# A change to a kernel

A Trainium2 kernel in Tile. Each change is traced through the code before it is run; then its result is given, and at the end why.

## The inputs

The reference program's inputs, by name, type and shape:

~~~text
r_batch_user: int32 [16384, 69]
r_batch_label: int32 [16384, 1]
L0_rec_emb: float32 [100001, 96]
L0_rec_W1: float32 [384, 64]
L0_rec_b1: float32 [64]
L0_rec_a1: float32 [64]
L0_rec_W2: float32 [64, 16]
L0_rec_b2: float32 [16]
L0_rec_W3: float32 [16, 1]
L0_rec_b3: float32 [1]
L0_rec_Wf1: float32 [1056, 200]
L0_rec_bf1: float32 [200]
L0_rec_af1: float32 [200]
L0_rec_Wf2: float32 [200, 80]
L0_rec_bf2: float32 [80]
L0_rec_af2: float32 [80]
L0_rec_Wf3: float32 [80, 1]
L0_rec_bf3: float32 [1]
L0_rec_window: float32 [10, 69]
~~~

## The kernel

This version passes the check below.

~~~python
from contextlib import ExitStack
import numpy as np
import concourse.bass as bass
import concourse.tile as tile
from concourse import mybir
from concourse._compat import with_exitstack
from concourse.masks import make_identity
F32 = mybir.dt.float32
BF16 = mybir.dt.bfloat16
I32 = mybir.dt.int32
AF = mybir.ActivationFunctionType
ALU = mybir.AluOpType
PSUM = bass.MemoryType.PSUM
P = 128
B, F, E, G = 16384, 69, 96, 10
ITEM_NUM = 100000
H1, H2 = 64, 16
D1, D2 = 200, 80
DH = D1 // 2
BLK = 128
NT = BLK * F // P
NBLK = B // BLK
NB = 8
NIT = NBLK // NB
NS = 9
S_DICE = float(1.0 / np.sqrt(1.0 + 1e-9))
S_BN = float(1.0 / np.sqrt(1.0 + 1e-5))
CHUNKS = [list(range(4 * k, 4 * k + 4)) for k in range(16)] + [[64, 65, 66], [67, 68]]
NCH = len(CHUNKS)
S0 = [min(c[0] * P // F, BLK - NS) for c in CHUNKS]
GROUPS = [(0, 43), (43, 86), (86, 128)]
def first_sample(t):
    return t * P // F
def last_sample(t):
    return (t * P + P - 1) // F
def sample_rows():
    rows = np.zeros((NS, BLK * F), np.float32)
    for ch, s0 in zip(CHUNKS, S0):
        at = np.arange(ch[0] * P, (ch[-1] + 1) * P)
        rows[at // F - s0, at] = 1.0
    return rows
def tile_samples():
    at = np.arange(BLK * F)
    n = at // F - (at // P * P) // F
    return np.eye(3, dtype=np.float32)[n].reshape(NT, P, 3).transpose(1, 0, 2).copy()
@with_exitstack
def rec_kernel(
    ctx: ExitStack,
    tc: tile.TileContext,
    idx: bass.AP,
    emb: bass.AP,
    W1: bass.AP,
    b1: bass.AP,
    a1: bass.AP,
    W2T: bass.AP,
    b2: bass.AP,
    W3: bass.AP,
    b3: bass.AP,
    Wf1: bass.AP,
    bf1: bass.AP,
    af1: bass.AP,
    Wf2: bass.AP,
    bf2: bass.AP,
    af2: bass.AP,
    Wf3: bass.AP,
    bf3: bass.AP,
    wtok: bass.AP,
    rows: bass.AP,
    tsamp: bass.AP,
    out: bass.AP,
):
    nc = tc.nc
    const = ctx.enter_context(tc.tile_pool(name="const", bufs=1))
    ident = const.tile([P, P], F32, name="ident")
    make_identity(nc, ident)
    w1 = const.tile([E, 4, H1], F32, name="w1")
    nc.sync.dma_start(out=w1, in_=W1.rearrange("(k e) h -> e k h", e=E))
    Cq = const.tile([E, H1], F32, name="Cq")
    nc.vector.tensor_add(Cq, w1[:, 0, :], w1[:, 2, :])
    Wp = w1[:, 3, :]
    caug = [const.tile([E + NS, NCH, H1], F32, name=f"caug{i}") for i in range(2)]
    A = const.tile([E, H1], F32, name="A")
    nc.vector.tensor_sub(A, w1[:, 1, :], w1[:, 2, :])
    for c in caug:
        nc.vector.tensor_copy(c[0:E], A.rearrange("e (o h) -> e o h", o=1).to_broadcast([E, NCH, H1]))
    b1r = const.tile([E + NS, 1, H1], F32, name="b1r")
    nc.sync.dma_start(
        out=b1r[E : E + NS], in_=b1.rearrange("(o q h) -> o q h", o=1, q=1).to_broadcast([NS, 1, H1])
    )
    uT = []
    for k, ch in enumerate(CHUNKS):
        n = len(ch) * P
        t = const.tile([E + NS, n], F32, name=f"uT{k}")
        nc.sync.dma_start(out=t[E : E + NS, :], in_=rows[:, ch[0] * P : ch[0] * P + n])
        uT.append(t)
    def column(ap, name, n, copies=1):
        t = const.tile([n * copies, 1], F32, name=name)
        for i in range(copies):
            nc.sync.dma_start(out=t[i * n : (i + 1) * n, :], in_=ap.rearrange("(n o) -> n o", o=1))
        return t
    def one_minus(t, name):
        r = const.tile(list(t.shape), F32, name=name)
        nc.vector.tensor_scalar(r, t, -1.0, 1.0, ALU.mult, ALU.add)
        return r
    a1c = column(a1, "a1c", H1, 2)
    na1c = one_minus(a1c, "na1c")
    w2t = const.tile([H2, 2, H1], F32, name="w2t")
    for i in range(2):
        nc.sync.dma_start(out=w2t[:, i, :], in_=W2T)
    w3 = const.tile([H2, 1], F32, name="w3")
    nc.sync.dma_start(out=w3, in_=W3)
    b2c = column(b2, "b2c", H2)
    b3r = const.tile([P, 1], F32, name="b3r")
    nc.sync.dma_start(out=b3r, in_=b3.rearrange("(o n) -> o n", o=1).to_broadcast([P, 1]))
    b2m = const.tile([H2, P], F32, name="b2m")
    nc.vector.tensor_copy(b2m, b2c.to_broadcast([H2, P]))
    v2 = const.tile([P, 2], F32, name="v2")
    nc.vector.memset(v2, 0.0)
    bb = const.tile([P, 1], F32, name="bb")
    R = const.tile([P, NT, 3 * G], F32, name="R")
    wf1 = const.tile([E, G + 1, D1], F32, name="wf1")
    nc.scalar.dma_start(out=wf1, in_=Wf1.rearrange("(k e) n -> e k n", e=E))
    wf2 = const.tile([DH, 2, D2], F32, name="wf2")
    nc.scalar.dma_start(out=wf2, in_=Wf2.rearrange("(k e) n -> e k n", e=DH))
    wf3 = const.tile([D2, 1], F32, name="wf3")
    nc.scalar.dma_start(out=wf3, in_=Wf3)
    bf1c = [column(bf1[i * DH : (i + 1) * DH], f"bf1c{i}", DH) for i in range(2)]
    af1c = [column(af1[i * DH : (i + 1) * DH], f"af1c{i}", DH) for i in range(2)]
    bf2c = column(bf2, "bf2c", D2)
    af2c = column(af2, "af2c", D2)
    bf3c = column(bf3, "bf3c", 1)
    naf1c = [one_minus(t, f"naf1c{i}") for i, t in enumerate(af1c)]
    naf2c = one_minus(af2c, "naf2c")
    sbf1 = []
    for i in range(2):
        t = const.tile([DH, 1], F32, name=f"sbf1_{i}")
        nc.vector.tensor_scalar_mul(t, bf1c[i], S_BN)
        sbf1.append(t)
    sbf2 = const.tile([D2, 1], F32, name="sbf2")
    nc.vector.tensor_scalar_mul(sbf2, bf2c, S_BN)
    zrow = const.tile([1, 512], BF16, name="zrow")
    nc.vector.memset(zrow, 0.0)
    with tc.tile_pool(name="prep", bufs=1) as prep, tc.tile_pool(name="prep_ps", bufs=1, space=PSUM) as pps:
        wt = prep.tile([P, NT, 1, G], F32, name="wt")
        nc.scalar.dma_start(out=wt.rearrange("p t o g -> p t (o g)"), in_=wtok)
        ts = prep.tile([P, NT, 3, 1], F32, name="ts")
        nc.scalar.dma_start(out=ts.rearrange("p t k o -> p t (k o)"), in_=tsamp)
        nc.vector.tensor_tensor(
            R.rearrange("p t (k g) -> p t k g", k=3),
            wt.to_broadcast([P, NT, 3, G]),
            ts.to_broadcast([P, NT, 3, G]),
            ALU.mult,
        )
        pv = pps.tile([P, 1], F32, name="pv")
        nc.tensor.matmul(pv, w2t.rearrange("a i h -> a (i h)"), w3, start=True, stop=True)
        for i in range(2):
            nc.vector.tensor_copy(v2[i * H1 : (i + 1) * H1, i : i + 1], pv[i * H1 : (i + 1) * H1, :])
        pb = pps.tile([P, 1], F32, name="pb")
        nc.tensor.matmul(pb, b2m, w3, start=True, stop=True)
        nc.vector.tensor_add(bb, pb, b3r)
    ipool = ctx.enter_context(tc.tile_pool(name="ipool", bufs=1))
    upool = ctx.enter_context(tc.tile_pool(name="upool", bufs=10))
    bpool = ctx.enter_context(tc.tile_pool(name="bpool", bufs=2))
    cpool = ctx.enter_context(tc.tile_pool(name="cpool", bufs=3))
    ps_tr = ctx.enter_context(tc.tile_pool(name="ps_tr", bufs=2, space=PSUM))
    ps_h = ctx.enter_context(tc.tile_pool(name="ps_h", bufs=2, space=PSUM))
    ps_acc = ctx.enter_context(tc.tile_pool(name="ps_acc", bufs=2, space=PSUM))
    ps_m = ctx.enter_context(tc.tile_pool(name="ps_m", bufs=2, space=PSUM))
    def gather(dst, index):
        nc.gpsimd.indirect_dma_start(
            out=dst,
            out_offset=None,
            in_=emb,
            in_offset=bass.IndirectOffsetOnAxis(ap=index, axis=0),
        )
    def block_head(bi, ids):
        q = bpool.tile([P, E], F32, tag="q", name=f"q{bi}")
        gather(q, ids[:, NB * NT + bi : NB * NT + bi + 1])
        pq = ps_m.tile([E, BLK], F32, tag="m", name=f"pq{bi}")
        nc.tensor.transpose(pq, q, ident)
        qT = bpool.tile([E, BLK], F32, tag="qT", name=f"qT{bi}")
        nc.vector.tensor_copy(qT, pq)
        per = 6
        for k0 in range(0, NCH, per):
            pc = ps_m.tile([P, per, H1], F32, tag="m", name=f"pc{bi}_{k0}")
            for k in range(per):
                s0 = S0[k0 + k]
                nc.tensor.matmul(pc[E : E + NS, k, :], qT[:, s0 : s0 + NS], Cq, start=True, stop=True)
            nc.vector.tensor_tensor(
                caug[bi % 2][E : E + NS, k0 : k0 + per, :],
                pc[E : E + NS],
                b1r[E : E + NS].to_broadcast([NS, per, H1]),
                ALU.add,
            )
        return qT
    def times_q(dst, src, t0, n, qT):
        at = 0
        while at < n:
            s, r = divmod(t0 + at, F)
            if r == 0 and n - at >= F:
                m = (n - at) // F
                nc.vector.tensor_tensor(
                    dst[:, at : at + m * F].rearrange("e (m f) -> e m f", f=F),
                    src[:, at : at + m * F].rearrange("e (m f) -> e m f", f=F),
                    qT[:, s : s + m].rearrange("e (m o) -> e m o", o=1).to_broadcast([E, m, F]),
                    ALU.mult,
                )
                at += m * F
            else:
                m = min(F - r, n - at)
                nc.vector.tensor_tensor(
                    dst[:, at : at + m],
                    src[:, at : at + m],
                    qT[:, s : s + 1].to_broadcast([E, m]),
                    ALU.mult,
                )
                at += m
    def pair_part1(bi, pr, ids, qT):
        name = f"{bi}_{pr}"
        u = upool.tile([P, 8, E], F32, tag="u", name=f"u{name}")
        ph = ps_h.tile([P, 512], F32, tag="h", name=f"ph{name}")
        sizes = []
        for j in range(2):
            k = 2 * pr + j
            ch = CHUNKS[k]
            n = len(ch) * P
            sizes.append(n)
            ptr = ps_tr.tile([E, 512], F32, tag="tr", name=f"ptr{name}_{j}")
            for i, t in enumerate(ch):
                gather(u[:, 4 * j + i, :], ids[:, bi * NT + t : bi * NT + t + 1])
                nc.tensor.transpose(ptr[:, i * P : (i + 1) * P], u[:, 4 * j + i, :], ident)
            nc.scalar.copy(uT[k][0:E, :], ptr[:, 0:n])
            quT = cpool.tile([E, 512], F32, tag="quT", name=f"quT{name}_{j}")
            times_q(quT, uT[k][0:E, :], ch[0] * P, n, qT)
            o = ph[j * H1 : (j + 1) * H1, 0:n]
            nc.tensor.matmul(o, caug[bi % 2][:, k, :], uT[k], start=True, stop=False)
            nc.tensor.matmul(o, Wp, quT[:, 0:n], start=False, stop=True)
        y = cpool.tile([P, 512], F32, tag="y", name=f"y{name}")
        g = cpool.tile([P, 512], F32, tag="g", name=f"g{name}")
        if sizes[0] == sizes[1]:
            parts = [(0, P, sizes[0])]
        else:
            parts = [(0, H1, sizes[0]), (H1, P, sizes[1])]
        for lo, hi, n in parts:
            gs = g[lo:hi, 0:n]
            nc.scalar.activation(gs, ph[lo:hi, 0:n], AF.Sigmoid, scale=S_DICE)
            nc.scalar.activation(gs, gs, AF.Identity, bias=a1c[lo:hi], scale=na1c[lo:hi])
            nc.vector.tensor_mul(y[lo:hi, 0:n], ph[lo:hi, 0:n], gs)
        return u, y
    def pair_part2(bi, pr, mask, u, y, acc):
        name = f"{bi}_{pr}"
        chs = CHUNKS[2 * pr], CHUNKS[2 * pr + 1]
        patt = ps_m.tile([P, 2, 4], F32, tag="m", name=f"patt{name}")
        for i in range(len(chs[0])):
            cols = slice(i * P, (i + 1) * P)
            if i < len(chs[1]):
                nc.tensor.matmul(patt[:, :, i], y[:, cols], v2, start=True, stop=True)
            else:
                nc.tensor.matmul(patt[:, 0, i : i + 1], y[0:H1, cols], v2[0:H1, 0:1], start=True, stop=True)
        w = cpool.tile([P, 2, 4], F32, tag="w", name=f"w{name}")
        rw = cpool.tile([P, 2, 4, 3 * G], F32, tag="rw", name=f"rw{name}")
        full = len(chs[0]) == len(chs[1]) == 4
        for lo, hi in [(0, 2)] if full else [(0, 1), (1, 2)]:
            t0, nt = chs[lo][0], sum(len(c) for c in chs[lo:hi])
            m = nt // (hi - lo)
            ws = w[:, lo:hi, 0:m]
            nc.vector.scalar_tensor_tensor(
                ws,
                patt[:, lo:hi, 0:m],
                bb,
                mask[:, bi * NT + t0 : bi * NT + t0 + nt].rearrange("p (j i) -> p j i", i=m),
                ALU.add,
                ALU.mult,
            )
            nc.vector.tensor_tensor(
                rw[:, lo:hi, 0:m, :],
                R[:, t0 : t0 + nt, :].rearrange("p (j i) g -> p j i g", i=m),
                ws.rearrange("p j (i o) -> p j i o", o=1).to_broadcast([P, hi - lo, m, 3 * G]),
                ALU.mult,
            )
        for j in range(2):
            for i, t in enumerate(chs[j]):
                lo, hi = first_sample(t), last_sample(t) + 1
                for gi, (a, b) in enumerate(GROUPS):
                    x, z = max(lo, a), min(hi, b)
                    if x >= z:
                        continue
                    if gi not in acc:
                        acc[gi] = ps_acc.tile([E, 512], F32, tag="acc", name=f"acc{bi}_{gi}")
                        nc.tensor.matmul(
                            acc[gi][:, 0 : (b - a) * G], zrow[:, 0:E], zrow[:, 0 : (b - a) * G], start=True, stop=False
                        )
                    last = z == b and t == ((b * F - 1) // P)
                    nc.tensor.matmul(
                        acc[gi][:, (x - a) * G : (z - a) * G],
                        u[:, 4 * j + i, :],
                        rw[:, j, i, (x - lo) * G : (z - lo) * G],
                        start=False,
                        stop=last,
                    )
                    if last:
                        nc.vector.tensor_copy(
                            acc["pooled"][:, :, a:b].rearrange("e g s -> e s g"),
                            acc[gi][:, 0 : (b - a) * G].rearrange("e (s g) -> e s g", g=G),
                        )
    def top_net(bi, pooled, qT, res):
        x1 = bpool.tile([DH, 2, BLK], F32, tag="x1", name=f"x1_{bi}")
        g1 = bpool.tile([DH, 2, BLK], F32, tag="g1", name=f"g1_{bi}")
        p1 = ps_m.tile([DH, 2, BLK], F32, tag="m", name=f"p1_{bi}")
        for i in range(2):
            for k in range(G + 1):
                nc.tensor.matmul(
                    p1[:, i, :],
                    wf1[:, k, i * DH : (i + 1) * DH],
                    pooled[:, k, :] if k < G else qT,
                    start=(k == 0),
                    stop=(k == G),
                )
        for i in range(2):
            nc.vector.tensor_scalar(x1[:, i, :], p1[:, i, :], S_BN, sbf1[i], ALU.mult, ALU.add)
        nc.scalar.activation(g1, x1, AF.Sigmoid, scale=S_DICE)
        for i in range(2):
            nc.scalar.activation(g1[:, i, :], g1[:, i, :], AF.Identity, bias=af1c[i], scale=naf1c[i])
        nc.vector.tensor_mul(x1, x1, g1)
        x2 = bpool.tile([D2, BLK], F32, tag="x2", name=f"x2_{bi}")
        g2 = bpool.tile([D2, BLK], F32, tag="g2", name=f"g2_{bi}")
        p2 = ps_m.tile([D2, BLK], F32, tag="m", name=f"p2_{bi}")
        for i in range(2):
            nc.tensor.matmul(p2, wf2[:, i, :], x1[:, i, :], start=(i == 0), stop=(i == 1))
        nc.vector.tensor_scalar(x2, p2, S_BN, sbf2, ALU.mult, ALU.add)
        nc.scalar.activation(g2, x2, AF.Sigmoid, scale=S_DICE)
        nc.scalar.activation(g2, g2, AF.Identity, bias=af2c, scale=naf2c)
        nc.vector.tensor_mul(x2, x2, g2)
        p3 = ps_m.tile([1, BLK], F32, tag="m", name=f"p3_{bi}")
        nc.tensor.matmul(p3, wf3, x2, start=True, stop=True)
        nc.vector.tensor_scalar(res[:, bi * BLK : (bi + 1) * BLK], p3, bf3c, None, ALU.add)
    out_v = out.rearrange("(n b) o -> n (o b)", n=NIT)
    with tc.For_i(0, NIT, 1) as it:
        ids = ipool.tile([P, NB * (NT + 1)], I32, name="ids")
        nc.sync.dma_start(out=ids, in_=idx[bass.ds(it, 1)].rearrange("o p n -> (o p) n"))
        mask = ipool.tile([P, NB * NT], F32, name="mask")
        nc.vector.tensor_scalar(mask, ids[:, 0 : NB * NT], float(ITEM_NUM), None, ALU.is_lt)
        res = ipool.tile([1, NB * BLK], F32, name="res")
        def finish(pend):
            bi, pr, u, y, acc, qT = pend
            pair_part2(bi, pr, mask, u, y, acc)
            if pr == NCH // 2 - 1:
                top_net(bi, acc["pooled"], qT, res)
        pend = None
        for bi in range(NB):
            qT = block_head(bi, ids)
            acc = {"pooled": bpool.tile([E, G, BLK], F32, tag="pooled", name=f"pooled{bi}")}
            for pr in range(NCH // 2):
                u, y = pair_part1(bi, pr, ids, qT)
                if pend is not None:
                    finish(pend)
                pend = (bi, pr, u, y, acc, qT)
        finish(pend)
        nc.sync.dma_start(out=out_v[bass.ds(it, 1)], in_=res)
def kernel(**inputs):
    import concourse.bacc as bacc
    from concourse.bass_utils import run_bass_kernel_spmd
    x = {k.removeprefix("L0_rec_").removeprefix("r_"): np.asarray(v) for k, v in inputs.items()}
    tokens = x["batch_user"].reshape(NIT, NB, NT, P).transpose(0, 3, 1, 2).reshape(NIT, P, NB * NT)
    labels = x["batch_label"].reshape(NIT, NB, BLK).transpose(0, 2, 1)
    arrays = {
        "idx": np.concatenate([tokens, labels], axis=2),
        "emb": x["emb"],
        "W1": x["W1"],
        "b1": x["b1"],
        "a1": x["a1"],
        "W2T": x["W2"].T,
        "b2": x["b2"],
        "W3": x["W3"],
        "b3": x["b3"],
        "Wf1": x["Wf1"],
        "bf1": x["bf1"],
        "af1": x["af1"],
        "Wf2": x["Wf2"],
        "bf2": x["bf2"],
        "af2": x["af2"],
        "Wf3": x["Wf3"],
        "bf3": x["bf3"],
        "wtok": np.tile(x["window"].T, (BLK, 1)).reshape(NT, P, G).transpose(1, 0, 2),
        "rows": sample_rows(),
        "tsamp": tile_samples(),
    }
    arrays = {f"in_{k}": np.ascontiguousarray(v) for k, v in arrays.items()}
    nc = bacc.Bacc("TRN2", target_bir_lowering=False, num_devices=1)
    args = [
        nc.dram_tensor(k, v.shape, mybir.dt.from_np(v.dtype), kind="ExternalInput").ap() for k, v in arrays.items()
    ]
    out = nc.dram_tensor("out_0", (B, 1), F32, kind="ExternalOutput").ap()
    with tile.TileContext(nc) as tc:
        rec_kernel(tc, *args, out)
    r = run_bass_kernel_spmd(nc, [arrays], core_ids=[0])
    return r.results[0]["out_0"]
~~~

## The check

Each version is built for the chip and then run in the instruction-level simulator with its race detector on. The run must end, and the outputs must be finite and agree with the reference within bounds. A version can fail by a data race, a semaphore race, a deadlock, NaN or inf, wrong values, a read of memory that it has not written, or a refusal by the build. The simulator fills memory that was never written with NaN and refuses most reads of bytes that still belong to an earlier tile. Tile gives a tile its slot at its first write; tiles of one tag take their slots in the order in which the code first writes them, while other ready work may be reordered; a deadlock over slots is found when the kernel is built.

## Change 1, to the kernel above

~~~diff
--- before.py
+++ after.py
@@ -22,23 +22,21 @@
 NBLK = B // BLK
 NB = 8
 NIT = NBLK // NB
-NS = 9
 S_DICE = float(1.0 / np.sqrt(1.0 + 1e-9))
 S_BN = float(1.0 / np.sqrt(1.0 + 1e-5))
 CHUNKS = [list(range(4 * k, 4 * k + 4)) for k in range(16)] + [[64, 65, 66], [67, 68]]
 NCH = len(CHUNKS)
-S0 = [min(c[0] * P // F, BLK - NS) for c in CHUNKS]
+NPR = NCH // 2
+NCOL = NB * (NT + 1)
+BUILD = {3: (0, 22), 4: (22, 43), 5: (43, 64), 6: (64, 85), 7: (85, 106), 8: (106, 128)}
 GROUPS = [(0, 43), (43, 86), (86, 128)]
 def first_sample(t):
     return t * P // F
 def last_sample(t):
     return (t * P + P - 1) // F
-def sample_rows():
-    rows = np.zeros((NS, BLK * F), np.float32)
-    for ch, s0 in zip(CHUNKS, S0):
-        at = np.arange(ch[0] * P, (ch[-1] + 1) * P)
-        rows[at // F - s0, at] = 1.0
-    return rows
+def pieces(k):
+    t0, t1 = CHUNKS[k][0] * P, (CHUNKS[k][-1] + 1) * P
+    return [(n, max(n * F, t0) - t0, min(n * F + F, t1) - t0) for n in range(t0 // F, (t1 - 1) // F + 1)]
 def tile_samples():
     at = np.arange(BLK * F)
     n = at // F - (at // P * P) // F
@@ -65,7 +63,6 @@
     Wf3: bass.AP,
     bf3: bass.AP,
     wtok: bass.AP,
-    rows: bass.AP,
     tsamp: bass.AP,
     out: bass.AP,
 ):
@@ -77,22 +74,16 @@
     nc.sync.dma_start(out=w1, in_=W1.rearrange("(k e) h -> e k h", e=E))
     Cq = const.tile([E, H1], F32, name="Cq")
     nc.vector.tensor_add(Cq, w1[:, 0, :], w1[:, 2, :])
-    Wp = w1[:, 3, :]
-    caug = [const.tile([E + NS, NCH, H1], F32, name=f"caug{i}") for i in range(2)]
-    A = const.tile([E, H1], F32, name="A")
-    nc.vector.tensor_sub(A, w1[:, 1, :], w1[:, 2, :])
-    for c in caug:
-        nc.vector.tensor_copy(c[0:E], A.rearrange("e (o h) -> e o h", o=1).to_broadcast([E, NCH, H1]))
-    b1r = const.tile([E + NS, 1, H1], F32, name="b1r")
-    nc.sync.dma_start(
-        out=b1r[E : E + NS], in_=b1.rearrange("(o q h) -> o q h", o=1, q=1).to_broadcast([NS, 1, H1])
-    )
-    uT = []
-    for k, ch in enumerate(CHUNKS):
-        n = len(ch) * P
-        t = const.tile([E + NS, n], F32, name=f"uT{k}")
-        nc.sync.dma_start(out=t[E : E + NS, :], in_=rows[:, ch[0] * P : ch[0] * P + n])
-        uT.append(t)
+    Wp = w1[:, 3:4, :]
+    A = const.tile([E, 1, H1], F32, name="A")
+    nc.vector.tensor_sub(A[:, 0, :], w1[:, 1, :], w1[:, 2, :])
+    b1b = const.tile([BLK, H1], F32, name="b1b")
+    nc.sync.dma_start(out=b1b, in_=b1.rearrange("(o h) -> o h", o=1).to_broadcast([BLK, H1]))
+    uTs = []
+    for i in range(4):
+        t = const.tile([E + 1, 1024], F32, name=f"uT{i}")
+        nc.vector.memset(t[E : E + 1, :], 1.0)
+        uTs.append(t)
     def column(ap, name, n, copies=1):
         t = const.tile([n * copies, 1], F32, name=name)
         for i in range(copies):
@@ -158,10 +149,12 @@
         pb = pps.tile([P, 1], F32, name="pb")
         nc.tensor.matmul(pb, b2m, w3, start=True, stop=True)
         nc.vector.tensor_add(bb, pb, b3r)
-    ipool = ctx.enter_context(tc.tile_pool(name="ipool", bufs=1))
+    ipool = ctx.enter_context(tc.tile_pool(name="ipool", bufs=2))
     upool = ctx.enter_context(tc.tile_pool(name="upool", bufs=10))
     bpool = ctx.enter_context(tc.tile_pool(name="bpool", bufs=2))
+    qpool = ctx.enter_context(tc.tile_pool(name="qpool", bufs=3))
     cpool = ctx.enter_context(tc.tile_pool(name="cpool", bufs=3))
+    dpool = ctx.enter_context(tc.tile_pool(name="dpool", bufs=2, space=bass.MemoryType.DRAM))
     ps_tr = ctx.enter_context(tc.tile_pool(name="ps_tr", bufs=2, space=PSUM))
     ps_h = ctx.enter_context(tc.tile_pool(name="ps_h", bufs=2, space=PSUM))
     ps_acc = ctx.enter_context(tc.tile_pool(name="ps_acc", bufs=2, space=PSUM))
@@ -173,70 +166,62 @@
             in_=emb,
             in_offset=bass.IndirectOffsetOnAxis(ap=index, axis=0),
         )
-    def block_head(bi, ids):
-        q = bpool.tile([P, E], F32, tag="q", name=f"q{bi}")
+    def block_head(n, ids):
+        bi = n % NB
+        q = bpool.tile([P, E], F32, tag="q", name=f"q{n}")
         gather(q, ids[:, NB * NT + bi : NB * NT + bi + 1])
-        pq = ps_m.tile([E, BLK], F32, tag="m", name=f"pq{bi}")
+        pq = ps_m.tile([E, BLK], F32, tag="m", name=f"pq{n}")
         nc.tensor.transpose(pq, q, ident)
-        qT = bpool.tile([E, BLK], F32, tag="qT", name=f"qT{bi}")
+        qT = qpool.tile([E, BLK], F32, tag="qT", name=f"qT{n}")
         nc.vector.tensor_copy(qT, pq)
-        per = 6
-        for k0 in range(0, NCH, per):
-            pc = ps_m.tile([P, per, H1], F32, tag="m", name=f"pc{bi}_{k0}")
-            for k in range(per):
-                s0 = S0[k0 + k]
-                nc.tensor.matmul(pc[E : E + NS, k, :], qT[:, s0 : s0 + NS], Cq, start=True, stop=True)
-            nc.vector.tensor_tensor(
-                caug[bi % 2][E : E + NS, k0 : k0 + per, :],
-                pc[E : E + NS],
-                b1r[E : E + NS].to_broadcast([NS, per, H1]),
-                ALU.add,
-            )
-        return qT
-    def times_q(dst, src, t0, n, qT):
-        at = 0
-        while at < n:
-            s, r = divmod(t0 + at, F)
-            if r == 0 and n - at >= F:
-                m = (n - at) // F
-                nc.vector.tensor_tensor(
-                    dst[:, at : at + m * F].rearrange("e (m f) -> e m f", f=F),
-                    src[:, at : at + m * F].rearrange("e (m f) -> e m f", f=F),
-                    qT[:, s : s + m].rearrange("e (m o) -> e m o", o=1).to_broadcast([E, m, F]),
-                    ALU.mult,
-                )
-                at += m * F
-            else:
-                m = min(F - r, n - at)
-                nc.vector.tensor_tensor(
-                    dst[:, at : at + m],
-                    src[:, at : at + m],
-                    qT[:, s : s + 1].to_broadcast([E, m]),
-                    ALU.mult,
-                )
-                at += m
-    def pair_part1(bi, pr, ids, qT):
-        name = f"{bi}_{pr}"
-        u = upool.tile([P, 8, E], F32, tag="u", name=f"u{name}")
-        ph = ps_h.tile([P, 512], F32, tag="h", name=f"ph{name}")
-        sizes = []
+        pc = ps_m.tile([BLK, H1], F32, tag="m", name=f"pc{n}")
+        nc.tensor.matmul(pc, qT, Cq, start=True, stop=True)
+        c = bpool.tile([BLK, H1], F32, tag="c", name=f"c{n}")
+        nc.vector.tensor_add(c, pc, b1b)
+        cd = dpool.tile([BLK, H1], F32, tag="cd", name=f"cd{n}")
+        nc.sync.dma_start(out=cd, in_=c)
+        M = bpool.tile([E + 1, BLK, H1], F32, tag="M", name=f"M{n}")
+        nc.sync.dma_start(out=M[E : E + 1], in_=cd.rearrange("(o n) h -> o n h", o=1))
+        return qT, M
+    def build(qT, M, a, b):
+        m = M[0:E, a:b, :]
+        nc.vector.tensor_tensor(
+            m,
+            Wp.to_broadcast([E, b - a, H1]),
+            qT[:, a:b].rearrange("e (m o) -> e m o", o=1).to_broadcast([E, b - a, H1]),
+            ALU.mult,
+        )
+        nc.vector.tensor_tensor(m, m, A.to_broadcast([E, b - a, H1]), ALU.add)
+    def fetch(i, bi, pr, ids):
+        u = upool.tile([P, 8, E], F32, tag="u", name=f"u{i}")
+        uT = uTs[i % len(uTs)]
         for j in range(2):
-            k = 2 * pr + j
-            ch = CHUNKS[k]
+            ch = CHUNKS[2 * pr + j]
+            ptr = ps_tr.tile([E, 512], F32, tag="tr", name=f"ptr{i}_{j}")
+            for k, t in enumerate(ch):
+                gather(u[:, 4 * j + k, :], ids[:, bi * NT + t : bi * NT + t + 1])
+                nc.tensor.transpose(ptr[:, k * P : (k + 1) * P], u[:, 4 * j + k, :], ident)
             n = len(ch) * P
-            sizes.append(n)
-            ptr = ps_tr.tile([E, 512], F32, tag="tr", name=f"ptr{name}_{j}")
-            for i, t in enumerate(ch):
-                gather(u[:, 4 * j + i, :], ids[:, bi * NT + t : bi * NT + t + 1])
-                nc.tensor.transpose(ptr[:, i * P : (i + 1) * P], u[:, 4 * j + i, :], ident)
-            nc.scalar.copy(uT[k][0:E, :], ptr[:, 0:n])
-            quT = cpool.tile([E, 512], F32, tag="quT", name=f"quT{name}_{j}")
-            times_q(quT, uT[k][0:E, :], ch[0] * P, n, qT)
-            o = ph[j * H1 : (j + 1) * H1, 0:n]
-            nc.tensor.matmul(o, caug[bi % 2][:, k, :], uT[k], start=True, stop=False)
-            nc.tensor.matmul(o, Wp, quT[:, 0:n], start=False, stop=True)
-        y = cpool.tile([P, 512], F32, tag="y", name=f"y{name}")
-        g = cpool.tile([P, 512], F32, tag="g", name=f"g{name}")
+            nc.scalar.copy(uT[0:E, j * 512 : j * 512 + n], ptr[:, 0:n])
+        return u
+    def hidden(i, pr, M):
+        uT = uTs[i % len(uTs)]
+        ph = ps_h.tile([P, 512], F32, tag="h", name=f"ph{i}")
+        both = [pieces(2 * pr), pieces(2 * pr + 1)]
+        for n in range(max(map(len, both))):
+            for j in range(2):
+                if n < len(both[j]):
+                    s, a, b = both[j][n]
+                    nc.tensor.matmul(
+                        ph[j * H1 : (j + 1) * H1, a:b],
+                        M[:, s, :],
+                        uT[:, j * 512 + a : j * 512 + b],
+                        start=True,
+                        stop=True,
+                    )
+        y = cpool.tile([P, 512], F32, tag="y", name=f"y{i}")
+        g = cpool.tile([P, 512], F32, tag="g", name=f"g{i}")
+        sizes = [len(CHUNKS[2 * pr + j]) * P for j in range(2)]
         if sizes[0] == sizes[1]:
             parts = [(0, P, sizes[0])]
         else:
@@ -246,9 +231,8 @@
             nc.scalar.activation(gs, ph[lo:hi, 0:n], AF.Sigmoid, scale=S_DICE)
             nc.scalar.activation(gs, gs, AF.Identity, bias=a1c[lo:hi], scale=na1c[lo:hi])
             nc.vector.tensor_mul(y[lo:hi, 0:n], ph[lo:hi, 0:n], gs)
-        return u, y
-    def pair_part2(bi, pr, mask, u, y, acc):
-        name = f"{bi}_{pr}"
+        return y
+    def attend(name, bi, pr, mask, y):
         chs = CHUNKS[2 * pr], CHUNKS[2 * pr + 1]
         patt = ps_m.tile([P, 2, 4], F32, tag="m", name=f"patt{name}")
         for i in range(len(chs[0])):
@@ -278,6 +262,9 @@
                 ws.rearrange("p j (i o) -> p j i o", o=1).to_broadcast([P, hi - lo, m, 3 * G]),
                 ALU.mult,
             )
+        return rw
+    def pool(name, pr, u, rw, acc):
+        chs = CHUNKS[2 * pr], CHUNKS[2 * pr + 1]
         for j in range(2):
             for i, t in enumerate(chs[j]):
                 lo, hi = first_sample(t), last_sample(t) + 1
@@ -286,7 +273,7 @@
                     if x >= z:
                         continue
                     if gi not in acc:
-                        acc[gi] = ps_acc.tile([E, 512], F32, tag="acc", name=f"acc{bi}_{gi}")
+                        acc[gi] = ps_acc.tile([E, 512], F32, tag="acc", name=f"acc{name}_{gi}")
                         nc.tensor.matmul(
                             acc[gi][:, 0 : (b - a) * G], zrow[:, 0:E], zrow[:, 0 : (b - a) * G], start=True, stop=False
                         )
@@ -335,28 +322,52 @@
         nc.tensor.matmul(p3, wf3, x2, start=True, stop=True)
         nc.vector.tensor_scalar(res[:, bi * BLK : (bi + 1) * BLK], p3, bf3c, None, ALU.add)
     out_v = out.rearrange("(n b) o -> n (o b)", n=NIT)
-    with tc.For_i(0, NIT, 1) as it:
-        ids = ipool.tile([P, NB * (NT + 1)], I32, name="ids")
-        nc.sync.dma_start(out=ids, in_=idx[bass.ds(it, 1)].rearrange("o p n -> (o p) n"))
-        mask = ipool.tile([P, NB * NT], F32, name="mask")
-        nc.vector.tensor_scalar(mask, ids[:, 0 : NB * NT], float(ITEM_NUM), None, ALU.is_lt)
-        res = ipool.tile([1, NB * BLK], F32, name="res")
-        def finish(pend):
-            bi, pr, u, y, acc, qT = pend
-            pair_part2(bi, pr, mask, u, y, acc)
-            if pr == NCH // 2 - 1:
-                top_net(bi, acc["pooled"], qT, res)
-        pend = None
-        for bi in range(NB):
-            qT = block_head(bi, ids)
-            acc = {"pooled": bpool.tile([E, G, BLK], F32, tag="pooled", name=f"pooled{bi}")}
-            for pr in range(NCH // 2):
-                u, y = pair_part1(bi, pr, ids, qT)
-                if pend is not None:
-                    finish(pend)
-                pend = (bi, pr, u, y, acc, qT)
-        finish(pend)
-        nc.sync.dma_start(out=out_v[bass.ds(it, 1)], in_=res)
+    def load_ids(it):
+        ids = ipool.tile([P, NCOL], I32, tag="ids", name=f"ids{it}")
+        nc.sync.dma_start(out=ids, in_=idx[it : it + 1].rearrange("o p n -> (o p) n"))
+        return ids
+    rounds, blocks, steps = {}, {}, []
+    def round_of(n):
+        it = n // NB
+        if it not in rounds:
+            ids = load_ids(it)
+            mask = ipool.tile([P, NB * NT], F32, tag="mask", name=f"mask{it}")
+            nc.vector.tensor_scalar(mask, ids[:, 0 : NB * NT], float(ITEM_NUM), None, ALU.is_lt)
+            rounds[it] = ids, mask, ipool.tile([1, NB * BLK], F32, tag="res", name=f"res{it}")
+        return rounds[it]
+    blocks[0] = block_head(0, round_of(0)[0])
+    for a, b in BUILD.values():
+        build(*blocks[0], a, b)
+    total = NBLK * NPR
+    us, ys, rws, accs = {}, {}, {}, {}
+    for i in range(total + 3):
+        if i < total:
+            n, pr = divmod(i, NPR)
+            if pr == 1 and n + 1 < NBLK:
+                round_of(n + 1)
+            if pr == 2 and n + 1 < NBLK:
+                blocks[n + 1] = block_head(n + 1, round_of(n + 1)[0])
+            if pr in BUILD and n + 1 < NBLK:
+                build(*blocks[n + 1], *BUILD[pr])
+        if 0 <= i - 1 < total:
+            n, pr = divmod(i - 1, NPR)
+            ys[i - 1] = hidden(i - 1, pr, blocks[n][1])
+        if 0 <= i - 2 < total:
+            n, pr = divmod(i - 2, NPR)
+            rws[i - 2] = attend(i - 2, n % NB, pr, round_of(n)[1], ys.pop(i - 2))
+        if 0 <= i - 3 < total:
+            n, pr = divmod(i - 3, NPR)
+            if pr == 0:
+                accs[n] = {"pooled": bpool.tile([E, G, BLK], F32, tag="pooled", name=f"pooled{n}")}
+            pool(n, pr, us.pop(i - 3), rws.pop(i - 3), accs[n])
+            if pr == NPR - 1:
+                res = round_of(n)[2]
+                top_net(n % NB, accs.pop(n)["pooled"], blocks.pop(n)[0], res)
+                if n % NB == NB - 1:
+                    nc.sync.dma_start(out=out_v[n // NB : n // NB + 1], in_=res)
+        if i < total:
+            n, pr = divmod(i, NPR)
+            us[i] = fetch(i, n % NB, pr, round_of(n)[0])
 def kernel(**inputs):
     import concourse.bacc as bacc
     from concourse.bass_utils import run_bass_kernel_spmd
@@ -382,7 +393,6 @@
         "Wf3": x["Wf3"],
         "bf3": x["bf3"],
         "wtok": np.tile(x["window"].T, (BLK, 1)).reshape(NT, P, G).transpose(1, 0, 2),
-        "rows": sample_rows(),
         "tsamp": tile_samples(),
     }
     arrays = {f"in_{k}": np.ascontiguousarray(v) for k, v in arrays.items()}
~~~

### Trace

1. The diff, hunk by hunk.
 - Constants: `NS`, `S0` and `sample_rows` go; `NPR`=9, `NCOL`=560, `BUILD` and `pieces` come.
 - Signature and array dict: `rows` is dropped.
 - Setup: `caug`, `b1r` and the 18 `uT` tiles go; `Wp`/`A` become [96,1,64]; `b1b` [128,64] and four `uTs` [97,1024] come.
 - Pools: `ipool` bufs 1 to 2; new `qpool` (3) and DRAM `dpool` (2).
 - `block_head`: one matmul into `pc`, then `c`, DRAM `cd`, and row 96 of `M` [97,128,64].
 - `times_q` goes; `build` writes `M[0:96]`.
 - `pair_part1` splits into `fetch` and `hidden`; `pair_part2` into `attend` and `pool`.
 - `tc.For_i` becomes a Python loop of 1152+3 steps; `ids`, `mask` and `res` gain tags.

2. Arguments. The signature ends `wtok, tsamp, out`, and the dict ends `"wtok"`, `"tsamp"`. Both drop `rows` from the same position, so positional `*args` still match. No remaining line uses `NS`, `S0` or `caug`. Closed.

3. Algebra of `hidden`. The old sum was A·u + Wp·(q*u) + (q·Cq + b1). Now `M[e,s,h]` = Wp[e,h]*q[e,s] + A[e,h], and row 96 is `c[s,h]` against a ones row of `uT`. The product M[:,s,:]ᵀ·uT gives the same sum. `pc` = qTᵀ·Cq is [128,64], samples on partitions, and `cd.rearrange("(o n) h -> o n h", o=1)` lays sample n at `M[96,n,:]`, which is what the matmul reads. Closed.

4. `pieces`. k=0: t0=0, t1=512; samples 0..7, the last being (7,483,512). k=1: first (7,0,40), since 8*69=552. k=11: t1=6144=89*69+3, so its last piece is (89,509,512), three columns wide. k=17: t0=8576, t1=8832; samples 124..127, first (124,0,49), last (127,187,256). Every column of each chunk is covered once and no piece is empty. Closed.

5. Does repeated `start=True` in one `ph` bank lose data? The Trainium skill's PSUM page states that `first_mm` clears bits over bank × quadrants, not data. Each piece is complete in one matmul and none accumulates afterwards, so a cleared bit costs nothing. The j=0 and j=1 outputs are at partitions 0..63 and 64..127, with K=97 in both. These are column tiles of one row position; the PSUM page allows different column tiles to access disjoint partitions of the same bank, and forbids only different row tiles. No collision.

6. Is every byte read by `hidden` written? The ones row comes from `nc.vector.memset(t[E : E + 1, :], 1.0)` over all 1024 columns, starting on partition 96, a quadrant edge. Rows 0..95 come from `nc.scalar.copy(uT[0:E, j * 512 : j * 512 + n], ...)`. At pr=8, n is 384 then 256, and the pieces stop at 384 and 256. `M[0:96]` is covered by `BUILD`: 0-22-43-64-85-106-128. `M[96]` is covered by one DMA of 8192 floats. Closed.

7. First trips. Block 0 is headed and built before the loop. i=0: only `fetch(0)`. i=1: `round_of(1)` returns round 0; `hidden(0, 0, M0)` uses `uTs[0]` fetched at i=0; then `fetch(1)`. i=2: `block_head(1)`, `hidden(1)`, `attend(0)`, `fetch(2)`. i=3: `build` 0..22 of block 1, then `hidden(2)`, `attend(1)`, `pool(0)` with `accs[0]` made at pr==0, then `fetch(3)`. i=8 builds 106..128. i=10 runs `hidden(9, 0, M1)` after all builds of block 1. Closed.

8. Slots of `M` (2). `M{n+1}` is first written at step 9n+2. The slot's former tile `M{n-1}` is last read by `hidden` of pair 9(n-1)+8, at step 9n, written earlier in program order. Does `qT` suffice with 3? `qT{n+1}` is written at 9n+2; `qT{n-2}` is last read in `top_net(n-2)` at 9(n-1)+2. With two slots, `top_net(n-1)` at 9n+2 would come after `block_head(n+1)`; the third slot removes that cycle. Closed by `bufs=3`.

9. Other slots. `u{i}` takes the slot of `u{i-10}`, pooled at step i-7. `uTs[i%4]` last served pair i-4, read at step i-3. `y` and `rw` have three slots each and are read one step after writing. `pooled{n}` follows `pooled{n-2}`, consumed by `top_net(n-2)`. `ids{it+1}` loads at pr==1 of block 8it+7; `ids{it-1}` was last read a round earlier. `res{it+1}` is first written well after the output DMA of `res{it-1}` was issued. `ps_m` rotates `pq`, `pc`, `patt`, `p1`, `p2`, `p3`; each is read by VectorE right after its matmuls and waits on no later `m` tile. No slot cycle appears.

10. `acc` over a block border: acc tiles for groups 0,1,2 rotate through two banks; a border tile opens the next before closing the last, so two are open. Block n's group 2 closes at pr=8, before block n+1 opens group 0 in the next step. The opening `zrow` matmul still clears its own bank. Closed.

11. DRAM round trip. `dma_start(out=cd, in_=c)` then `dma_start(out=M[E : E + 1], in_=cd...)`, both on the sync queue. Is queue order enough? The DMA page says two DMAs through one engine are not ordered; a completion wait is required. `cd` is a pool tile, so its write and read are tracked accesses and the read gets that wait. A bare DRAM tensor name is not involved. Matmuls reading `M[:, s, :]` likewise depend on the DMA and on `build`. The waits of these two DMAs point to earlier work: `c`, the `M` slot, `cd`. Closed.

12. Operand legality. `build` reads `Wp` and `qT` from SBUF at partition 0 and writes partition 0. `tensor_add(c, pc, b1b)` has one PSUM input. `pc` is 256 bytes per partition. PSUM pools remain 2+2+2+2 banks. Gathers stay on gpsimd with SBUF destinations. Closed.

13. SBUF. `M` 2×32768=65536; other `bpool` tags (q 384, c 256, pooled 5120, x1, g1, x2, g2 3072) 2×8832=17664; `upool` 30720; `cpool` about 15300; `ipool` 2×8544=17088; `qpool` 1536; const about 38000 (uTs 16384, wf1 8800, R 8280, rest small). The total is about 186,000 against about 212,992. It fits with more than 5 KiB spare.

14. Unrolling. `top_net` keeps `name=f"x1_{bi}"` with bi=n%8, so names repeat across rounds. Slot sharing goes by tag, so repetition alone does not conflict; still, whether the builder demands unique names is not printed. Semaphores are no longer reset per round: 8960 gathers × 16 over eight software-DMA processors is near 18,000 counts each. This remains a residual risk, together with build length.

15. Last trips. i=1152: `hidden(1151)`, `attend(1150)`, `pool(1149)`. i=1154: `pool(1151)`, pr=8, `top_net(7,...)`, then the output of `out_v[15:16]`. No lookahead passes block 127 because of `n + 1 < NBLK`. Closed.

16. Weighing. No fault was found on any printed line. The riskiest new access is the matmul read of `M[96]` after the DRAM bounce, closed by `cd` being a `dpool` tile and by the single DMA into `M[E : E + 1]`. What remains is the size of the unrolled program and its repeated names. The forecast is a pass.

Verdict before the run: it passes the check (chance of passing: 82 in 100).

### Result

The version passed the check. It also gave the right result on a Trainium2 chip.

## Why change 1 passed

A near version deadlocked:

~~~text
DeadlockException: Deadlock detected!
Tile ids2_11543 (needed by I-11544, InstDMACopy from kernel.py::326) is waiting for a slot of tag 'ids' of pool 'ipool' (bufs=2); all of that tag's slots are held by ids0_179, ids1_5481.
Tile qT2_1022 (needed by I-1023, InstTensorCopy from kernel.py::175) is waiting for a slot of tag 'qT' of pool 'bpool' (bufs=2); all of that tag's slots are held by qT0_190, qT1_314.
Tile acc1_2_1593 (needed by I-1594, InstMatmult from kernel.py::276) is waiting for a slot of tag 'acc' of pool 'ps_acc' (bufs=2); all of that tag's slots are held by acc1_0_1185, acc1_1_1354.
[cut]
~~~

From that version to this one:

~~~diff
--- before.py
+++ after.py
@@ -153,4 +153,5 @@
     upool = ctx.enter_context(tc.tile_pool(name="upool", bufs=10))
     bpool = ctx.enter_context(tc.tile_pool(name="bpool", bufs=2))
+    qpool = ctx.enter_context(tc.tile_pool(name="qpool", bufs=3))
     cpool = ctx.enter_context(tc.tile_pool(name="cpool", bufs=3))
     dpool = ctx.enter_context(tc.tile_pool(name="dpool", bufs=2, space=bass.MemoryType.DRAM))
@@ -172,5 +173,5 @@
         pq = ps_m.tile([E, BLK], F32, tag="m", name=f"pq{n}")
         nc.tensor.transpose(pq, q, ident)
-        qT = bpool.tile([E, BLK], F32, tag="qT", name=f"qT{n}")
+        qT = qpool.tile([E, BLK], F32, tag="qT", name=f"qT{n}")
         nc.vector.tensor_copy(qT, pq)
         pc = ps_m.tile([BLK, H1], F32, tag="m", name=f"pc{n}")
~~~

The near version broke at `qT`. `block_head(n + 1, ...)` runs at pr == 2 of block n, step 9n+2. In that same step, later in the code, `top_net` reads the `qT` of block n-1 in `pooled[:, k, :] if k < G else qT`. So three `qT` tiles are live, and `qpool` with `bufs=3` holds them.

The near version kept `qT` in `bpool` with two slots. Its message says so: `qT2_1022` waits while `qT0_190` and `qT1_314` hold both. `qT0` is freed only after `top_net` of block 0.

The cut message does not name the other half of the cycle; likely it is tag `m`. `pc2` is a matmul on `qT2`, and `p1_0`, the PSUM tile through which `top_net` reads `qT0`, is first written after `pc2` in the code. By the stated rule, tiles of one tag are first written in code order, so `p1_0` waits for `pc2`, `pc2` for `qT2`, and `qT2` for `p1_0`'s matmuls. The waits for `acc1_2_1593` and `ids2_11543` are likely consequences.

The rule comes from the check's text, the held slots from the message.

The trace in hindsight. The forecast was right. Step 8 decided it: it found three live `qT` tiles and that two slots would make a cycle, though it did not give the link through tag `m`.

Step 10 is false: "a border tile opens the next before closing the last, so two are open". Tile 23 holds the end of sample 42; at gi = 0, z == 43 and (43*69-1)//128 = 23, so `last` holds and the copy is written before gi = 1 opens its tile. Tile 46 does the same at 86.

Step 16 names `M[96]` as the riskiest access; the near version failed not there but at the slots of `qT`. The result settles step 14's doubts about repeated names and unreset semaphores, and the chip run also gave the right result.

To carry over. When a loop is software-pipelined by writing the next block's head before the previous block's tail, count for each tag the tiles still unread at the new tile's first write. Then follow shared PSUM tags, whose first writes keep code order, for a path back from the waiting tile to the reader that would free its slot.
